# A change to a kernel

A Trainium2 kernel in raw Bass. Each change is traced through the code before it is run; then its result is given, and at the end why.

## The inputs

From the reference program:

~~~python
kernel_name = 'mk_decoder_preln_d2_seqx_r4_01ad80'
~~~

The reference program's inputs, by name, type and shape:

~~~text
x: float32 [2, 1024, 256]
ctx_768: float32 [2, 77, 192]
mask_BxS2_bf1: bool [2, 77]
L0_attn_w_qkv: float32 [768, 256]
L0_attn_w_proj: float32 [256, 256]
L0_xattn_Wq: float32 [256, 256]
L0_xattn_Wk: float32 [192, 256]
L0_xattn_Wv: float32 [192, 256]
L0_xattn_Wo: float32 [256, 256]
L0_ffn_Wg: float32 [256, 8]
L0_ffn_bg: float32 [8]
L0_ffn_We: float32 [8, 256, 256]
L0_ffn_be: float32 [8, 256]
L1_attn_Wi: float32 [256, 256]
L1_attn_bi: float32 [256]
L1_attn_Wh: float32 [256, 256]
L1_attn_bh: float32 [256]
L1_xattn_wq: float32 [256, 256]
L1_xattn_bq: float32 [256]
L1_xattn_wk: float32 [192, 256]
L1_xattn_bk: float32 [256]
L1_xattn_wv: float32 [192, 256]
L1_xattn_bv: float32 [256]
L1_xattn_wo: float32 [256, 256]
L1_xattn_bo: float32 [256]
L1_ffn_router_w: float32 [16, 256]
L1_ffn_correction_bias: float32 [16]
L1_ffn_gate_w: float32 [16, 256, 64]
L1_ffn_up_w: float32 [16, 256, 64]
L1_ffn_down_w: float32 [16, 64, 256]
L1_ffn_shared_gate_w: float32 [512, 256]
L1_ffn_shared_up_w: float32 [512, 256]
L1_ffn_shared_down_w: float32 [256, 512]
~~~

## The kernel

This version passes the check below. Parts that the changes do not touch are left out, as marked.

~~~python
from contextlib import ExitStack
import numpy as np
import concourse.bass as bass
from concourse import mybir
F32 = mybir.dt.float32
BF16 = mybir.dt.bfloat16
F16 = mybir.dt.float16
F32R = mybir.dt.float32r
U8 = mybir.dt.uint8
ALU = mybir.AluOpType
ACT = mybir.ActivationFunctionType
AX = mybir.AxisListType
P = 128
B, S, D = 2, 1024, 256
# ... lines 15 to 17 left out
HG = 4
# ... lines 19 to 29 left out
MH = HID // P
MS = 512 // P
class Prog:
    def __init__(self, nc, ctx):
        self.nc, self.ctx, self.stage = nc, ctx, ""
        self.sems = []
    def sb(self, name, shape, dt=F32, ctx=None):
        return (ctx or self.ctx).enter_context(self.nc.sbuf_tensor(self.stage + name, shape, dt))
    def sem(self, name):
        self.sems.append(self.nc.alloc_semaphore(name=name))
# ... lines 40 to 48 left out
def constants(g):
# ... lines 50 to 58 left out
    zeroed, filled = g.sem("zeroed"), g.sem("filled")
    with nc.Block() as block:
        @block.vector
        def _(v):
            for t, value in ((g.ident, 0.0), (g.identb, 0.0), (g.mask_qk, 0.0), (g.mask_kq, 0.0), (g.neg_half, -0.5),
                             (g.tie8, 1.0), (g.tie16, 1.0), (g.sel_pair, 0.0)):
                v.memset(t[:], value).then_inc(zeroed, 1)
        @block.gpsimd
        def _(pool):
            pool.wait_ge(zeroed, 8)
            for t in (g.ident, g.identb):
                pool.affine_select(out=t[:], in_=t[:], compare_op=ALU.not_equal, fill=1.0, base=0,
                                   pattern=[[-1, P]], channel_multiplier=1).then_inc(filled, 1)
            pool.affine_select(out=g.mask_qk[:], in_=g.mask_qk[:], compare_op=ALU.is_ge, fill=-BIG, base=0,
                               pattern=[[-1, P]], channel_multiplier=1).then_inc(filled, 1)
            pool.affine_select(out=g.mask_kq[:], in_=g.mask_kq[:], compare_op=ALU.is_ge, fill=-BIG, base=0,
                               pattern=[[1, P]], channel_multiplier=-1).then_inc(filled, 1)
            for t, e in ((g.tie8, E0), (g.tie16, E1)):
                pool.affine_select(out=t[:], in_=t[:], compare_op=ALU.is_ge, fill=0.0, base=-1,
                                   pattern=[[1, e], [-1, e]], channel_multiplier=0).then_inc(filled, 1)
            for n in range(2):
                pool.affine_select(out=g.sel_pair[:].rearrange("p m (a i) -> p m a i", a=2),
                                   in_=g.sel_pair[:].rearrange("p m (a i) -> p m a i", a=2),
                                   compare_op=ALU.not_equal, fill=1.0, base=-QD * n,
                                   pattern=[[-2, MH - MS], [-1, 2], [0, 64]], channel_multiplier=1).then_inc(filled, 1)
                pool.wait_ge(filled, 7 + n)
class Rehearsal:
    def __init__(self):
        self.waits, self.signals = [], []
    def wait_ge(self, sem, count):
        self.waits.append((sem, count))
    def then_inc(self, sem, by):
        self.signals.append((sem, by))
        return self
    def issue(self, *args, **kwargs):
        return self
    matmul = transpose = activation = tensor_tensor = tensor_scalar = scalar_tensor_tensor = issue
    tensor_copy = tensor_reduce = reciprocal = memset = bn_stats = bn_aggr = dma_start = issue
    def result(self):
        waits, signals = self.waits, self.signals
        self.waits, self.signals = [], []
        return waits, signals
class Kind:
    def __init__(self, engine, name, count, cost, rank, after, opens=None, closes=None, chain=None, behind=None):
        self.engine, self.name, self.count, self.cost, self.rank, self.after = engine, name, count, cost, rank, after
        self.opens, self.closes, self.chain, self.behind = opens, closes, chain, behind
        self.next, self.waits, self.ready = 0, None, None
SEEN = {"pe": 0.18, "act": 0.10, "v": 0.06, "pool": 0.15, "sp": 2.0}
PERIOD = 0.79
LATE0 = 0.3
# ... lines 109 to 114 stand in the diff
        self.order = {e: [] for e in SEEN}
        self.bank_of, self.freed = {}, {}
        self.log = []
    def add(self, engine, name, count, cost, rank, after=None, **more):
        if not callable(cost):
            cost = (lambda value: lambda i: value)(cost)
        self.kinds.append(Kind(engine, name, count, cost, rank, SEEN[engine] if after is None else after, **more))
    def make(self, programs, trial):
        reached = {}
# ... lines 124 to 131 stand in the diff
                k.waits, k.signals = trial[k.engine].result()
            t = 0.0
            for sem, count in k.waits:
                times = reached.get(sem.name, ())
                if len(times) < count:
                    return None
                t = max(t, times[count - 1])
            return t
        def expected(e):
            if last_chain is None:
                return None
            start, phase = last_chain
            ahead = [(k.chain(k.next) - phase - 1e-6) % PERIOD for k in by_engine[e] if k.chain and k.next < k.count]
            return start + min(ahead) if ahead else None
        left = sum(k.count for k in self.kinds)
        guarded = True
        while left:
# ... lines 149 to 154 stand in the diff
                    if k.ready is None:
                        k.ready = ready_at(k)
                        if k.ready is None:
                            continue
                    at = max(free[e], k.ready)
                    if k.opens and k.opens(k.next) is not None:
# ... lines 161 to 174 stand in the diff
                guarded = False
                continue
            guarded = True
            if best is None:
                held = [key for key, b in self.bank_of.items() if b not in [r[1] for r in idle] and
                        all(self.bank_of[x] != b for x in list(self.bank_of)[list(self.bank_of).index(key) + 1:])]
                raise ValueError(f"no order found, held {held}: " + ", ".join(
                    f"{k.name} {k.next} of {k.count}" for k in self.kinds if k.next < k.count))
            (at, _, _), k, cost = best
            i, e = k.next, k.engine
            if k.opens and k.opens(i) is not None:
                room = min(idle, key=lambda b: b[0])
# ... lines 187 to 192 stand in the diff
            for n, (sem, by) in enumerate(k.signals):
                after = k.after[n] if isinstance(k.after, tuple) else k.after
                times = reached.setdefault(sem.name, [])
                times += [max(at + cost + after, times[-1] if times else 0.0)] * by
            if k.closes and k.closes(i) is not None:
                sem = k.signals[-1][0]
                idle.append((at + cost + SEEN[e], self.bank_of[k.closes(i)], (sem, len(reached[sem.name]))))
            if k.chain:
                last_chain = (at, k.chain(i))
# ... lines 202 to 217 stand in the diff
NK = S // (2 * P)
MIDDLE = 5 * HALF
MIDDLE_INPUTS = 2 * (MIDDLE // HALF + 1)
TC = 4
CW = TC * P
QW = 2 * P
ROWS = 3 * DH
PARTS = [(0, 0), (0, 1), (1, 0)]
VW = DH + 1
VP = H * VW + QD - VW
NR = MH - MS
MASKED = -65504.0
def tile_of(j):
    c, i, b = j // TC, j // 2 % 2, j % 2
    return c, i, b, b * (S // P) + 2 * c + i
def column(j):
    _, i, b, _ = tile_of(j)
    return P * (2 * b + i)
def both(h):
    return slice(h, h + S // P + 1, S // P)
def halves(o):
    return o[:, 0:D].rearrange("p (k n) -> p k n", k=KD)
class Stage:
    def __init__(self, g, ctx, name, banks, late):
        self.g, self.ctx, self.name, self.nc = g, ctx, name, g.nc
        g.stage = name
        self.plan = Plan(range(len(banks)), late)
        self.banks = banks
        self.ops = {e: {} for e in SEEN}
    def sb(self, name, shape, dt=F32):
        return self.g.sb(name, shape, dt, ctx=self.ctx)
    def sems(self, name, names):
        return {k: self.g.sem(f"{self.name}{name}_{k}") for k in names.split()}
    def add(self, engine, name, op, count, cost, rank, after=None, **more):
        self.ops[engine][name] = op
        self.plan.add(engine, name, count, cost, rank, after, **more)
    def bank(self, *key):
        return self.banks[self.plan.bank_of.get(key, 0)]
    def take(self, pe, *key):
        if self.plan.freed.get(key):
            pe.wait_ge(*self.plan.freed[key])
        return self.bank(*key)
    def run(self, last):
        trial = {e: Rehearsal() for e in SEEN}
        self.plan.make(self.ops, trial)
        order, ops = self.plan.order, self.ops
        with self.nc.Block() as block:
            @block.sync
            def _(sp):
                for name, i in order["sp"]:
                    ops["sp"][name](sp, i)
                for sem, count in last:
                    sp.wait_ge(sem, count)
            @block.tensor
            def _(pe):
                for name, i in order["pe"]:
                    ops["pe"][name](pe, i)
            @block.scalar
            def _(act):
                for name, i in order["act"]:
                    ops["act"][name](act, i)
            @block.vector
            def _(v):
                for name, i in order["v"]:
                    ops["v"][name](v, i)
            @block.gpsimd
            def _(pool):
                for name, i in order["pool"]:
                    ops["pool"][name](pool, i)
class ChunkNorm:
    def __init__(self, st, name, first, end, ready, rank, ring=1, behind=None):
        self.st, self.g, self.name, self.first, self.ready, self.ring = st, st.g, name, first, ready, ring
# ... lines 290 to 294 left out
        r2 = lambda step: lambda h: rank(first + 2 * h) + step
        st.add("v", name + "_sums", self.sums, n, 0.42, r(0.1))
        st.add("v", name + "_moments", self.moments, n, 0.17, r(0.2))
        st.add("v", name + "_eps", self.eps, n // 2, 0.17, r2(0.3))
        st.add("pool", name + "_power", self.power, n // 2, 1.1, r2(0.4))
        st.add("v", name + "_normalise", self.normalise, n, 0.49, r(0.5))
        st.add("pe", name + "_turn", self.turn, n, 0.25, r(0.6), opens=lambda i: (name, i), behind=behind)
    def sums(self, v, i):
        t = tile_of(self.first + i)[3]
        if self.ready(i):
            v.wait_ge(*self.ready(i))
        v.bn_stats(self.g.bn[:, t, :], self.g.x[:, t, :]).then_inc(self.s["sums"], 1)
    def moments(self, v, i):
        t = tile_of(self.first + i)[3]
        v.wait_ge(self.s["sums"], i + 1)
        v.bn_aggr(self.g.mv[:, t, :], self.g.bn[:, t, :]).then_inc(self.s["moments"], 1)
    def eps(self, v, h):
        t = both(self.first // 2 + h)
        v.wait_ge(self.s["moments"], 2 * h + 2)
        v.tensor_scalar(self.g.ve[:, t], self.g.mv[:, t, 1], EPS, None, ALU.add).then_inc(self.s["eps"], 1)
    def power(self, pool, h):
        t = both(self.first // 2 + h)
        pool.wait_ge(self.s["eps"], h + 1)
        pool.tensor_tensor(self.g.rs[:, t], self.g.ve[:, t], self.g.neg_half[:, 0:B], ALU.pow).then_inc(self.s["power"], 1)
    def normalise(self, v, i):
        t = tile_of(self.first + i)[3]
        v.wait_ge(self.s["power"], i // 2 + 1)
        if i >= self.ring:
            v.wait_ge(self.s["turned"], i - self.ring + 1)
        v.tensor_scalar(self.xn[:, i % self.ring], self.g.x[:, t, :], self.g.mv[:, t, 0:1], self.g.rs[:, t:t + 1],
                        ALU.subtract, ALU.mult).then_inc(self.s["xn"], 1)
    def turn(self, pe, i):
        o = self.st.take(pe, self.name, i)
        pe.wait_ge(self.s["xn"], i + 1)
        for k in range(KD):
            last = pe.transpose(o[:, k * P:(k + 1) * P], self.xn[:, i % self.ring, k * P:(k + 1) * P], self.g.ident[:])
        last.then_inc(self.s["turned"], 1)
    def bank(self, i):
        return halves(self.st.bank(self.name, i))
class Recurrence:
    def __init__(self, st, w, first, end, norm, xT, rank):
        self.st, self.g, self.w, self.first, self.end, self.xT, self.norm = st, st.g, w, first, end, xT, norm
        self.s = st.sems("rnn", "started hi_ready full_ready lo_ready summed zeroed injected")
        self.pieces = [(parity, m, k) for parity in range(2) for m in range(KD) for k in range(KD + 1)]
        self.piece_at = {HALF * (h - 1) + 16 + 8 * i + (1 - parity): (h, parity, m, k, i)
                         for h in range(2, NH) for i, (parity, m, k) in enumerate(self.pieces)}
        self.clear_at = {HALF * (h - 1) + 2 + parity: (h, parity) for h in range(2, NH) for parity in range(2)}
# ... lines 342 to 347 stand in the diff
        st.add("v", "sub", self.sub, n - (end == S), lambda i: 0.161 + 0.25 * (first + i in self.clear_at),
               lambda i: rank, after=0.054, chain=lambda i: 0.275)
        st.add("pe", "hi", self.hi, n - self.fresh, 0.213, lambda i: rank, chain=lambda i: 0.226)
        st.add("pe", "lo", self.lo, n - self.fresh,
               lambda i: 0.117 + 0.27 * (first + i + self.fresh in self.piece_at), lambda i: rank, after=0.177,
               chain=lambda i: 0.49)
    def of_step(self, t):
        return (self.g.b0, self.g.b1)[t % 2][:].rearrange("p (m b t) -> p m b t", m=KD, b=B)
    def z(self, t):
        return self.of_step(t)[:, :, :, t // 2 % P]
    def inject(self, pe, h, parity, m, k, first=False):
        o = self.of_step(parity)[:, m, :, 64 * (h % 2):64 * (h % 2) + 64]
        if k < KD:
            x = self.xT[:, h % 3, k].rearrange("p b (t two) -> p b t two", two=2)[:, :, :, parity]
            return pe.matmul(o, self.w.wil[:, k, m * P:(m + 1) * P], x, start=first, stop=False, skip_group_check=True)
        return pe.matmul(o, self.w.bsum[0:1, m * P:(m + 1) * P],
                         self.w.lift_row[0:1, :].rearrange("p (b t) -> p b t", b=B),
                         start=False, stop=True, skip_group_check=True)
    def start(self, pe, _):
        pe.wait_ge(self.norm.s["stored"], 4)
        pe.wait_ge(self.w.s["lifted"], 1)
        pe.wait_ge(self.w.s["b_in"], 1)
        pe.wait_ge(self.w.s["row_in"], 1)
        for h in range(2):
            for parity, m, k in self.pieces:
                last = self.inject(pe, h, parity, m, k, first=h == 0 and m == 0 and k == 0)
        last.then_inc(self.s["started"], 1)
    def product(self, pe, t, a, part, k, m):
        return pe.matmul(self.z(t)[:, m], self.w.whp[:, a, k, m * P:(m + 1) * P],
                         self.g.hp16[:, (t - 1) % 2, part, k, :], start=False, stop=True, skip_group_check=True)
    def hi(self, pe, i):
        t = self.first + i + self.fresh
        if t == 1:
            pe.wait_ge(self.w.s["w_lo"], 1)
        if t - 2 in self.clear_at and t - 2 >= self.first:
            h, parity = self.clear_at[t - 2]
            pe.wait_ge(self.s["zeroed"], 2 * (h - 2) + parity + 1 - self.cleared_before)
        if t > self.first:
            pe.wait_ge(self.s["hi_ready"], t - self.first)
        for k in range(KD):
# ... lines 388 to 393 stand in the diff
            pe.wait_ge(self.s["lo_ready"], t - self.first)
        for k in range(KD):
            for m in range(KD):
                last = self.product(pe, t, 0, 1, k, m)
        last.then_inc(self.s["summed"], 1)
        if t in self.piece_at:
            h, parity, m, k, at = self.piece_at[t]
            pe.wait_ge(self.norm.s["stored"], 2 * h + 2 - self.norm.first)
            last = self.inject(pe, h, parity, m, k)
            if at == len(self.pieces) - 1:
                last.then_inc(self.s["injected"], 1)
    def tanh(self, act, i):
        t = self.first + i
        if t == 0:
            act.wait_ge(self.s["started"], 1)
        else:
            act.wait_ge(self.s["summed"], i + 1 - self.fresh)
        if self.fresh and t >= 4 * HALF and t % HALF == 0:
            act.wait_ge(self.back, 2 * (t // HALF - 4) + 2)
        act.activation(self.g.hp16[:, t % 2, 0], self.z(t), ACT.Tanh, scale=1 / LIFT).then_inc(self.s["hi_ready"], 1)
        act.activation(self.g.hist[:, :, :, t % (4 * HALF)], self.z(t), ACT.Tanh, scale=1 / LIFT
                       ).then_inc(self.s["full_ready"], 1)
    def sub(self, v, i):
        t = self.first + i
        v.wait_ge(self.s["full_ready"], i + 1)
        v.tensor_tensor(self.g.hp16[:, t % 2, 1], self.g.hist[:, :, :, t % (4 * HALF)], self.g.hp16[:, t % 2, 0],
                        ALU.subtract).then_inc(self.s["lo_ready"], 1)
        if t in self.clear_at:
            h, parity = self.clear_at[t]
            v.memset(self.of_step(parity)[:, :, :, 64 * (h % 2):64 * (h % 2) + 64], 0.0).then_inc(self.s["zeroed"], 1)
    def store_input(self, act, i):
        j = self.norm.first + i
        h, b = j // 2, j % 2
        act.wait_ge(self.norm.s["turned"], i + 1)
        if self.fresh and h in (3, 4):
            act.wait_ge(self.s["started"], 1)
        if self.fresh and h >= 5:
            act.wait_ge(self.s["injected"], h - 4)
        act.activation(self.xT[:, h % 3, :, b, :], self.norm.bank(i), ACT.Copy).then_inc(self.norm.s["stored"], 1)
class AddHistory:
    def __init__(self, st, rnn, first, end, rank):
        self.st, self.g, self.rnn, self.first = st, st.g, rnn, first
        self.s = st.sems("back", "turned xup")
        st.add("pe", "back", self.turn, end - first, 0.25, lambda i: rank(first + i), opens=lambda i: ("back", i))
        st.add("v", "hx", self.update, end - first, 0.43, lambda i: rank(first + i) + 0.05, closes=lambda i: ("back", i))
    def turn(self, pe, i):
        o = self.st.take(pe, "back", i)
# ... lines 441 to 444 left out
        at = HALF * (h % 4)
        for k in range(KD):
            last = pe.transpose(o[:, k * P:(k + 1) * P], self.g.hist[:, k, b, at:at + P], self.g.ident[:])
# ... lines 448 to 453 left out
class Merge:
    def __init__(self, st, name, chunks, wo, summed, rank, bo=None, one_row=None, w_in=None):
        self.st, self.g, self.name, self.wo, self.bo, self.one_row, self.summed = st, st.g, name, wo, bo, one_row, summed
# ... lines 457 to 470 left out
        st.add("pe", name + "_turn", self.turn, TC * n, 0.25, t(0.41), opens=lambda j: (name + "b", j),
               behind=[(name + "_y", lambda j: self.K * (j - 1))])
# ... lines 473 to 532 left out
class Projection:
    def __init__(self, st, name, blocks, xT, norm, w_in, block, rank):
        self.st, self.name, self.M, self.xT, self.norm, self.w_in, self.block = st, name, blocks, xT, norm, w_in, block
# ... lines 536 to 538 left out
        M = blocks
        r = lambda step: lambda n: rank(n // M) + step
        st.add("pe", name + "_make", self.make, NK * M * B * KD, 0.43, lambda i: rank(i // (M * B * KD)) + 0.09,
               opens=lambda i: (name, i // (B * KD)) if i % (B * KD) == 0 else None,
               behind=[(norm.name + "_turn", lambda i: TC * (i // (M * B * KD) + 1))])
# ... lines 544 to 587 left out
class SelfAttention:
    def __init__(self, st, w, ln, xT, rank):
        self.st, self.g, self.w, self.rank = st, st.g, w, rank
# ... lines 591 to 613 left out
        self.items.sort(key=lambda item: item[0])
# ... lines 615 to 642 left out
        st.add("pe", "self_scores", self.scores, len(self.score_items), self.score_cost,
               lambda i: of_block(self.score_items[i][0]) + 0.3, opens=lambda i: ("self_s", i),
               behind=[("self_values", lambda i: self.score_items[i][0] - 1)])
# ... lines 646 to 683 left out
    def load_k(self, sp, c):
# ... lines 685 to 688 left out
        for b in range(B):
            for p in range(2):
                for r, (_, part) in enumerate(PARTS):
                    row = 64 * p + DH * r
                    at = CW * c + QW * b
                    sp.dma_start(self.ks[row:row + DH, b, :, QW * c:QW * c + QW],
                                 self.g.k_scr[part, :, at:at + QW].rearrange("(r p d) t -> p d r t", p=2, d=DH)[p]
# ... lines 696 to 700 left out
    def first_pass(self, pe, i):
# ... lines 702 to 706 left out
        for e in range(heads):
            h = head + e
            at = P * n * e
            diagonal = self.is_diagonal(i)
            last = pe.matmul(o[:, at:at + P * n], self.qs[:, h, column(j):column(j) + P],
                             self.ks[:, b, h // 2, P * first:P * first + P * n], start=True, stop=not diagonal)
            if diagonal:
                last = pe.matmul(o[:, at + P * n - P:at + P * n], self.g.identb[:], self.g.mask_qk[:], start=False, stop=True)
# ... lines 715 to 774 left out
    def values(self, pe, n):
# ... lines 776 to 783 left out
        for e in range(HG):
            at = VW * (HG * hg + e)
            last = pe.matmul(o[QD * e:QD * e + QD, QW * b + first:QW * b + QW], self.va[:, b * (S // P) + kb, at:at + QD],
                             self.pr[:, n % 2, e, first:QW], start=kb == 0, stop=kb == 2 * c + 1,
                             tile_position=(0, QD * e), skip_group_check=True)
        last.then_inc(self.s["pv"], 1)
class CrossAttention:
    def __init__(self, st, name, w, ln, xT, scr, rank, first=None):
        self.st, self.g, self.name, self.w, self.rank = st, st.g, name, w, rank
# ... lines 793 to 805 left out
        st.add("pool", name + "_fill", self.fill, 3, 3.0, lambda i: early(i) + 100, behind=first)
# ... lines 807 to 824 left out
        st.add("pe", name + "_scores", self.scores, 2 * len(self.units), 0.23, lambda i: of_unit(i // 2) + 0.3,
               opens=lambda i: (name + "s", i), behind=[(name + "_values", lambda i: i // 2 - 1)])
# ... lines 827 to 969 left out
    def values(self, pe, u):
# ... lines 971 to 976 left out
        for e in range(HG):
            at = VW * (HG * hg + e)
            last = pe.matmul(o[QD * e:QD * e + QD, QW * b:QW * b + QW], self.vc[0:M2, b, at:at + QD],
                             self.pr[0:M2, u % 2, e, :], start=True, stop=True, tile_position=(0, QD * e),
                             skip_group_check=True)
        last.then_inc(self.s["pv"], 1)
class LinearExperts:
    STEPS = 13
    def __init__(self, st, w, ln, xT, rank):
        self.st, self.g, self.w, self.ln, self.xT = st, st.g, w, ln, xT
# ... lines 987 to 990 left out
        self.s = st.sems("lin", "gates chain gexp wT wTkept made bias mixed")
        r = lambda step: lambda c: rank(c) + step
        S_ = self.STEPS
        st.add("pe", "lin_gates", self.gates, 2 * NH, 0.2, lambda j: rank(j // TC) + 0.1,
               opens=lambda j: ("lin_gates", j // TC) if j % TC == 0 else None,
               behind=[("n4_turn", lambda j: TC * (j // TC + 1))])
# ... lines 997 to 1001 left out
        st.add("pe", "lin_make", self.make, 2 * NH * E0 * KD, 0.43, lambda i: rank(i // (E0 * KD * TC)) + 0.2,
               opens=lambda i: ("lin", i // (2 * KD)) if i % (2 * KD) == 0 else None,
               behind=[("lin_turn", lambda i: i // (E0 * KD * TC) + 1), ("lin_bias", lambda i: i // (E0 * KD))])
        st.add("pe", "lin_bias", self.bias, 2 * NH, 0.43, lambda j: rank(j // TC) + 0.21, opens=lambda j: ("lin_b", j),
               behind=[("lin_make", lambda j: E0 * KD * j)])
# ... lines 1007 to 1013 left out
    def gates(self, pe, j):
# ... lines 1015 to 1019 left out
        at = E0 * (column(j) // P)
        acc(pe, o[:, at:at + E0], [(self.xT[:, k, column(j):column(j) + P], self.w.wg[:, k, :]) for k in range(KD)]
            ).then_inc(self.s["gates"], 1)
    def route(self, v, i):
# ... lines 1024 to 1031 left out
        if i:
            v.wait_ge(self.s["chain"], i)
        self.route_step(v, c, step).then_inc(self.s["chain"], 1)
# ... lines 1035 to 1064 left out
    def exp(self, act, c):
        act.wait_ge(self.s["chain"], self.STEPS * c + 9)
        act.activation(self.gate[:], self.gate[:], ACT.Exp).then_inc(self.s["gexp"], 1)
    def turn(self, pe, c):
        o = self.st.take(pe, "lin_w", c)
        pe.wait_ge(self.s["chain"], self.STEPS * (c + 1))
# ... lines 1071 to 1093 left out
    def mix(self, v, i):
# ... lines 1095 to 1103 left out
        v.wait_ge(self.s["chain"], self.STEPS * (j // TC + 1))
# ... lines 1105 to 1108 left out
class GatedExperts:
    STEPS = 32
    def __init__(self, st, w, ln, rank, out):
        self.st, self.g, self.w, self.ln = st, st.g, w, ln
# ... lines 1113 to 1123 left out
        self.s = st.sems("gat", "xh xl logits ex chain cT cph cpl cleared made th sv hm spread hc down fx stored")
# ... lines 1125 to 1133 left out
        st.add("pe", "gat_logits", self.logits, TC * n, 0.5, of_tile(0.06),
               opens=lambda j: ("gat_logits", j // TC) if j % TC == 0 else None,
               behind=[(ln.name + "_turn", lambda j: TC * (j // TC + 1))])
# ... lines 1137 to 1143 left out
        st.add("pe", "gat_make", self.make, n * MH * 12, 0.228, lambda i: rank(i // (12 * MH)) + 0.2,
               opens=lambda i: ("gat", i // 6) if i % 6 == 0 else None,
               behind=[("gat_down", lambda i: TC * (i // 12 - 2))])
# ... lines 1147 to 1149 left out
        st.add("pe", "gat_spread", self.spread, n * NR, 0.22, lambda i: rank(i // NR) + 0.22,
               opens=lambda i: ("gat_s", i),
               behind=[("gat_make", lambda i: 12 * (MH * self.routed[i][0] + self.routed[i][1] + 1))])
# ... lines 1153 to 1165 left out
    def keep_low(self, v, j):
        v.wait_ge(self.s["xh"], j + 1)
        at = column(j)
        v.tensor_tensor(self.xl[:, :, at:at + P], self.ln.bank(j), self.xh[:, :, at:at + P], ALU.subtract
                        ).then_inc(self.s["xl"], 1)
    def logits(self, pe, j):
# ... lines 1172 to 1176 left out
        at, p = column(j), column(j) // P
        acc(pe, o[:, E1 * p:E1 * p + E1],
            [(x[:, k, at:at + P], wt[:, k, :])
             for x, wt in ((self.xh, self.w.wr_hi), (self.xh, self.w.wr_lo), (self.xl, self.w.wr_hi))
             for k in range(KD)]).then_inc(self.s["logits"], 1)
    def exp(self, act, c):
        act.wait_ge(self.s["logits"], TC * (c + 1))
        if c:
            act.wait_ge(self.s["chain"], self.STEPS * (c - 1) + 1)
        act.activation(self.ex[:], self.st.bank("gat_logits", c)[:, 0:TC * E1].rearrange("p (t e) -> p t e", e=E1),
                       ACT.Exp, scale=-1.0).then_inc(self.s["ex"], 1)
    def route(self, v, i):
# ... lines 1189 to 1195 left out
        if i:
            v.wait_ge(self.s["chain"], i)
        self.route_step(v, step).then_inc(self.s["chain"], 1)
# ... lines 1199 to 1255 left out
    def turn_comb(self, pe, c):
        o = self.st.take(pe, "gat_c", c)
        pe.wait_ge(self.s["chain"], self.STEPS * (c + 1))
# ... lines 1259 to 1273 left out
    def make(self, pe, i):
        c, m = self.blocks[i // 12]
        j, at = i // 6 % 2, i % 6
        o = self.st.bank("gat", i // 6)
        if at == 0:
# ... lines 1279 to 1281 left out
        wt, x = ((self.w.w_hi[j], self.xh), (self.w.w_lo[j], self.xh), (self.w.w_hi[j], self.xl))[at // KD]
        k = at % KD
        last = pe.matmul(o[:], wt[:, k, m * P:(m + 1) * P], x[:, k, :], start=at == 0, stop=at == 5)
        if at == 5:
# ... lines 1286 to 1301 left out
        v.scalar_tensor_tensor(out=self.hT[:, i % 3, :], in0=self.th[:, i % 3, :], scalar=0.5,
                               in1=self.st.bank("gat", 2 * i + 1)[:], op0=ALU.mult, op1=ALU.mult
                               ).then_inc(self.s["hm"], 1)
    def spread(self, pe, i):
        c, m = self.routed[i]
        o = self.st.take(pe, "gat_s", i)
        pe.wait_ge(self.s["cpl"], c + 1)
        pe.matmul(o[:], self.g.sel_pair[0:QD + E1, m - MS, :], self.cps[0:QD + E1, :], start=True, stop=True
                  ).then_inc(self.s["spread"], 1)
    def weigh(self, v, i):
        c, m = self.routed[i]
        n = MH * c + m
        v.wait_ge(self.s["hm"], n + 1)
        v.wait_ge(self.s["spread"], i + 1)
        v.tensor_tensor(self.hT[:, n % 3, :], self.hT[:, n % 3, :], self.st.bank("gat_s", i)[:], ALU.mult
                        ).then_inc(self.s["hc"], 1)
    def down(self, pe, i):
        c, m, p = i // (MH * TC), i // TC % MH, i % TC
        n = MH * c + m
        o = self.st.bank("gat_d", c, p // 2)
        if m == 0 and p % 2 == 0:
            o = self.st.take(pe, "gat_d", c, p // 2)
        if i == 0:
            pe.wait_ge(*self.w.w_in)
        if p == 0 and m < MS:
            pe.wait_ge(self.s["hm"], n + 1)
        if p == 0 and m >= MS:
            pe.wait_ge(self.s["hc"], NR * c + m - MS + 1)
        last = pe.matmul(o[:, D * (p % 2):D * (p % 2) + D], self.hT[:, n % 3, P * p:P * p + P], self.w.wd[:, m, :],
                         start=m == 0 and p % 2 == 0, stop=m == MH - 1, skip_group_check=True)
        if p == TC - 1:
            last.then_inc(self.s["down"], 1)
    def update(self, v, j):
        x, p = self.g.x[:, tile_of(j)[3], :], column(j) // P
        v.wait_ge(self.s["down"], MH * (j // TC + 1))
        v.tensor_tensor(x, self.st.bank("gat_d", j // TC, p // 2)[:, D * (p % 2):D * (p % 2) + D], x, ALU.add
                        ).then_inc(self.s["fx"], 1)
    def store(self, sp, h):
        sp.wait_ge(self.s["fx"], 2 * h + 2)
        sp.dma_start(self.ov[:, both(h), :], self.g.x[:, both(h), :]).then_inc(self.s["stored"], 16)
class Weights:
    pass
def recurrence_weights(g, st, a):
    w = Weights()
    w.wil, w.whp = g.sb("wil", [P, KD, D]), g.sb("whp", [P, 2, KD, D], F16)
    w.bsum, w.lift_row = g.sb("bsum", [1, D]), g.sb("lift_row", [1, P])
    w.s = st.sems("rw", "wi_in wh_in bias_in lifted w_hi w_lo b_in row_in")
# ... lines 1349 to 1355 stand in the diff
        w.s = st.sems("w", "w_in wo_in va_ones qs_zeros ks_ones ctx_in q_in mask8_in mask_in mask_neg rows experts_in")
        x_in = [g.sem(f"f_x_in{c}") for c in range(NK)]
        xT1, xT2, xT4, xT3 = sb("xT1", [P, KD, CW]), sb("xT2", [P, KD, CW]), sb("xT4", [P, KD, CW]), g.xT3
        w.wqkv, w.wo = sb("wqkv", [P, KD, 3 * D]), sb("wo", [P, KD, D])
        w.zero_row = sb("zero_row", [1, CW], F16)
        wx = Weights()
        wx.wq, wx.wo = sb("x_wq", [P, KD, D]), sb("x_wo", [P, KD, D])
        wx.bq = wx.bv = wx.bo = wx.one_row = None
        wx.ones16, wx.mask_neg = sb("ones16", [1, M2], F16), sb("mask_neg", [1, B * M2], F16)
        mask8, mask_row = sb("mask8", [P, B * M2], U8), sb("mask_row", [P, B * M2])
        wx.mask_row, wx.zero_row = mask_row, w.zero_row
        wx.ctx_in, wx.q_in = (w.s["ctx_in"], 48), (w.s["q_in"], 32)
        wx.mask_in, wx.rows_in = (w.s["mask_in"], 1), (w.s["rows"], 2)
        we = Weights()
        we.wg, we.we, we.be, we.bg = sb("wg", [P, KD, E0]), sb("we", [P, KD, E0 * D]), sb("be", [E0, D]), sb("bg", [P, E0])
        we.experts_in = (w.s["experts_in"], 16 * (3 + KD))
        def rank(base):
            return lambda c: 1000 * c + base
        def tile_rank(base):
            return lambda j: 1000 * (j // TC) + base
        ln1 = ChunkNorm(st, "n1", 0, 2 * NH, lambda i: (x_in[i // TC], 32), tile_rank(0), ring=2,
                        behind=[("qk_make", lambda i: 16 * (i // TC)), ("self_v", lambda i: KD * TC * (i // TC))])
        attn = SelfAttention(st, w, ln1, xT1, rank(10))
        ln2 = ChunkNorm(st, "n2", 0, 2 * NH, lambda i: (attn.merge.s["xup"], i + 1), tile_rank(20),
                        behind=[("xq_make", lambda i: 8 * (i // TC))])
        early = attn.pr[:].rearrange("p a h n -> p (a h n)")
        wx.wk = early[0:CK, 0:2 * D].rearrange("p (k n) -> p k n", k=2)
        wx.wv = early[0:CK, 2 * D:4 * D].rearrange("p (k n) -> p k n", k=2)
        wx.cT = early[0:CK, 4 * D:4 * D + 2 * B * M2].rearrange("p (k n) -> p k n", k=2)
        cross = CrossAttention(st, "x", wx, ln2, xT2, (g.qx_scr, g.kx_scr), rank(30), [("n1_power", lambda i: 2)])
        early_x = cross.pr[:].rearrange("p a h n -> p (a h n)")
        wi = early_x[:, 0:KD * D].rearrange("p (k n) -> p k n", k=KD)
        wh = early_x[:, KD * D:2 * KD * D].rearrange("p (k n) -> p k n", k=KD)
        bb = early_x[0:1, 2 * KD * D:2 * KD * D + 2 * D].rearrange("p (k n) -> p k n", k=2)
        ln4 = ChunkNorm(st, "n4", 0, 2 * NH, lambda i: (cross.merge.s["xup"], i + 1), tile_rank(40),
                        behind=[("lin_make", lambda i: E0 * KD * TC * (i // TC))])
        experts = LinearExperts(st, we, ln4, xT4, rank(50))
        ln3 = ChunkNorm(st, "n3", 0, MIDDLE_INPUTS, lambda i: (experts.s["mixed"], (E0 + 1) * (i + 1)), tile_rank(60))
        rnn = Recurrence(st, rw, 0, MIDDLE, ln3, xT3, -5000)
        rnn.back = AddHistory(st, rnn, 0, 2 * TC, tile_rank(2900)).s["turned"]
        def load_x(sp, c):
            src = a["x"].rearrange("(t p) d -> p t d", p=P)
            for b in range(B):
                at = b * (S // P) + 2 * c
                sp.dma_start(g.x[:, at:at + 2, :], src[:, at:at + 2, :]).then_inc(x_in[c], 16)
        def load(sp, i):
            if i == 0:
# ... lines 1403 to 1447 left out
        def prepare(v, i):
# ... lines 1449 to 1453 left out
                v.tensor_tensor(rw.bsum[:], bb[:, 0, :], bb[:, 1, :], ALU.add).then_inc(rw.s["b_in"], 1)
            if i == 2:
                v.wait_ge(rw.s["w_hi"], 1)
                v.scalar_tensor_tensor(out=rw.whp[:, 1], in0=wh, scalar=LIFT, in1=rw.whp[:, 0], op0=ALU.mult,
                                       op1=ALU.subtract).then_inc(rw.s["w_lo"], 1)
        def lift(act, _):
            act.wait_ge(rw.s["wh_in"], 16)
            act.activation(rw.whp[:, 0], wh, ACT.Copy, scale=LIFT).then_inc(rw.s["w_hi"], 1)
        def store1(act, i):
            c = i // TC
            act.wait_ge(ln1.s["turned"], i + 1)
            if c:
                act.wait_ge(attn.proj.s["made"], 2 * KD * c)
                act.wait_ge(attn.s["vmade"], TC * c)
            act.activation(xT1[:, :, column(i):column(i) + P], ln1.bank(i), ACT.Copy).then_inc(ln1.s["stored"], 1)
        def store2(act, i):
            c = i // TC
            act.wait_ge(ln2.s["turned"], i + 1)
            if c:
                act.wait_ge(cross.proj.s["made"], KD * c)
            act.activation(xT2[:, :, column(i):column(i) + P], ln2.bank(i), ACT.Copy).then_inc(ln2.s["stored"], 1)
        def store4(act, i):
            c = i // TC
            act.wait_ge(ln4.s["turned"], i + 1)
            if c:
                act.wait_ge(experts.s["made"], TC * E0 // 2 * c)
                act.wait_ge(experts.s["gates"], TC * c)
            act.activation(xT4[:, :, column(i):column(i) + P], ln4.bank(i), ACT.Copy).then_inc(ln4.s["stored"], 1)
        def guard_self(act):
            act.wait_ge(cross.s["kmade"], KD)
            act.wait_ge(cross.s["vmade"], B)
        def guard_cross(act):
            act.wait_ge(rw.s["lifted"], 1)
            act.wait_ge(rw.s["b_in"], 1)
            act.wait_ge(rw.s["w_lo"], 1)
        attn.guard, cross.guard = guard_self, guard_cross
        st.add("sp", "load_x", load_x, NK, 1.3, lambda c: -4000 + 1000 * c * (c < 2) + 300 * c, after=5.0)
        st.add("sp", "load", load, 6, 2.0, lambda i: -3900 + 100 * i, after=5.0)
        st.add("pool", "fill", fill, 6, lambda i: (0.3, 7.0, 7.0, 7.0, 0.3, 0.5)[i], lambda i: -3000 + i,
               behind=[("n1_power", lambda i: 2)])
        st.add("v", "fill_v", fill_v, 3, lambda i: (5.0, 0.3, 0.3)[i], lambda i: -3000 + i)
        st.add("v", "prepare", prepare, 3, 0.4, lambda i: -2000 + i)
        st.add("act", "lift", lift, 1, 0.5, lambda i: -2000)
        st.add("act", "n1_store", store1, 2 * NH, 0.35, tile_rank(0.7), closes=lambda i: ("n1", i))
        st.add("act", "n2_store", store2, 2 * NH, 0.35, tile_rank(20.7), closes=lambda i: ("n2", i))
        st.add("act", "n4_store", store4, 2 * NH, 0.35, tile_rank(40.7), closes=lambda i: ("n4", i))
        st.add("act", "n3_store", rnn.store_input, MIDDLE_INPUTS, 0.35, tile_rank(60.7), closes=lambda i: ("n3", i))
# ... lines 1501 to 1507 stand in the diff
        w = Weights()
        w.s = st.sems("w", "ctx_in q_in rows w_in whole_in whole_split wr_split")
        wx = Weights()
        wx.wq, wx.wo, wx.wk, wx.wv = sb("wq", [P, KD, D]), sb("wo", [P, KD, D]), sb("wk", [CK, 2, D]), sb("wv", [CK, 2, D])
        wx.cT, wx.bq, wx.bk = sb("cT", [CK, 2, B * M2]), sb("bq", [P, KD]), sb("bk", [P, KD])
        wx.bv, wx.bo, wx.one_row = sb("bv", [P, D]), sb("bo", [1, D]), sb("one_row", [1, P])
        wx.ones16, wx.zero_row = sb("ones16", [1, M2], F16), sb("zero_row", [1, CW], F16)
        wx.ctx_in, wx.q_in, wx.rows_in, wx.mask_in = (w.s["ctx_in"], 80), (w.s["q_in"], 64), (w.s["rows"], 3), None
        w.w_hi = [sb(f"w_hi{j}", [P, KD, HID], F32R) for j in range(2)]
        w.w_lo = [sb(f"w_lo{j}", [P, KD, HID], F32R) for j in range(2)]
        w.wd, w.work = sb("wd", [P, MH, D]), sb("work", [P, 6, CW])
        w.wr, w.cb = sb("wr", [P, KD, E1]), sb("cb", [P, E1])
        w.wr_hi, w.wr_lo = sb("wr_hi", [P, KD, E1], F32R), sb("wr_lo", [P, KD, E1], F32R)
        w.w_in = (w.s["w_in"], 48)
        whole = w.work[:].rearrange("p a n -> p (a n)").rearrange("p (k n) -> p k n", k=KD)
        xT5 = sb("xT5", [P, KD, CW])
        def rank(base):
            return lambda c: 1000 * c + base
        def tile_rank(base):
            return lambda j: 1000 * (j // TC) + base
        ln3 = ChunkNorm(st, "n3", MIDDLE_INPUTS, 2 * NH, lambda i: None, lambda j: -6000 if j < MIDDLE_INPUTS + 2 else 150 * j)
        rnn = Recurrence(st, rw, MIDDLE, S, ln3, g.xT3, -5000)
        history = AddHistory(st, rnn, 2 * TC, 2 * NH, tile_rank(-500))
        def ready5(i):
            return None if i < 2 * TC else (history.s["xup"], i - 2 * TC + 1)
        ln5 = ChunkNorm(st, "n5", 0, 2 * NH, ready5, tile_rank(10), ring=2,
                        behind=[("xq_make", lambda i: 8 * (i // TC))])
        cross = CrossAttention(st, "x", wx, ln5, xT5, (g.qx_scr, g.kx_scr), rank(30))
        cross.guard = None
        ln6 = ChunkNorm(st, "n6", 0, 2 * NH, lambda i: (cross.merge.s["xup"], i + 1), tile_rank(40),
                        behind=[("gat_make", lambda i: 12 * MH * (i // TC))])
        experts = GatedExperts(st, w, ln6, rank(50), out)
        def load(sp, i):
            if i == 0:
                sp.dma_start(wx.cT[:], a["ctxT"].rearrange("(k p) n -> p k n", p=CK)).then_inc(w.s["ctx_in"], 16)
                sp.dma_start(wx.wk[:], a["L1_xattn_wk"].rearrange("(k p) n -> p k n", p=CK)).then_inc(w.s["ctx_in"], 16)
                sp.dma_start(wx.wv[:], a["L1_xattn_wv"].rearrange("(k p) n -> p k n", p=CK)).then_inc(w.s["ctx_in"], 16)
                sp.dma_start(wx.bv[:], a["L1_xattn_bv"].partition_broadcast(P)).then_inc(w.s["ctx_in"], 16)
                with nc.allow_non_contiguous_dma("256 biases"):
                    sp.dma_start(wx.bk[:], a["L1_xattn_bk"].rearrange("(k p) -> p k", p=P)).then_inc(w.s["ctx_in"], 16)
            if i == 1:
                with nc.allow_non_contiguous_dma("256 biases"):
                    sp.dma_start(wx.bq[:], a["L1_xattn_bq"].rearrange("(k p) -> p k", p=P)).then_inc(w.s["q_in"], 16)
                sp.dma_start(wx.wq[:], a["L1_xattn_wq"].rearrange("(k p) n -> p k n", p=P)).then_inc(w.s["q_in"], 16)
                sp.dma_start(wx.bo[:], a["L1_xattn_bo"].partition_broadcast(1)).then_inc(w.s["q_in"], 16)
                sp.dma_start(wx.wo[:], a["L1_xattn_wo"].rearrange("(k p) n -> p k n", p=P)).then_inc(w.s["q_in"], 16)
# ... lines 1554 to 1598 left out
        st.run([(experts.s["stored"], 16 * NH)])
def decoder(nc, a, out):
    with ExitStack() as ctx:
        g = Prog(nc, ctx)
        g.b0, g.b1, g.b2, g.b3, g.b4, g.b5, g.b6, g.b7 = (
            ctx.enter_context(nc.psum_tensor(f"b{i}", [P, 512], F32)) for i in range(8))
# ... lines 1605 to 1651 left out
~~~

## The check

Each version is built for the chip and then run in the instruction-level simulator with its race detector on. The run must end, and the outputs must be finite and agree with the reference within bounds. A version can fail by a data race, a semaphore race, a deadlock, NaN or inf, wrong values, a read of memory that it has not written, or a refusal by the build. The simulator fills memory that was never written with NaN and refuses most reads of bytes that still belong to an earlier tile. The race detector takes semaphore waits and drains, with what follows from them, as order. Queue order serves between TensorE's matmuls and transposes, except in the row-tile case below; on another engine it does not order a compute instruction's write after an earlier compute instruction's read, whatever the distance. It also counts as data races, when nothing orders them, two engines on one PSUM bank and 32-partition quadrant, reads included; two matmuls from different row tiles of one tiling mode into one bank and quadrant; and two Pool instructions in which different Q7 cores both read or both write the same 16 partitions, the cores being counted from each operand's start partition. A wait on an engine's compute instruction covers its earlier compute instructions. Most reads of SBUF or PSUM bytes last written under another tensor's name are refused, padding included.

## Change 1, to the kernel above

~~~diff
--- before.py
+++ after.py
@@ -109,6 +109,9 @@
 LATE1 = 0.06
 PATIENCE = 6.0
 FULL_CLOCK = 2300
+LEAST_GAP = 0.1
+BURST_STEPS = 32
+BURST = 1.7
 class Plan:
     def __init__(self, banks, late):
         self.kinds, self.banks, self.late = [], list(banks), late
@@ -124,8 +127,13 @@
         idle = [(0.0, b, None) for b in self.banks]
         free = {e: 0.0 for e in SEEN}
         by_engine = {e: [k for k in self.kinds if k.engine == e and k.count] for e in SEEN}
-        placed = {k.name: k for k in self.kinds}
+        by_name = {k.name: k for k in self.kinds}
         last_chain = None
+        run = [0.0]
+        def burst(k):
+            if not k.chain or k.name != "hi" or k.next % BURST_STEPS != BURST_STEPS - 1:
+                return 0.0
+            return max(0.0, BURST - (free["pe"] - run[0]))
         def ready_at(k):
             if k.waits is None:
                 programs[k.engine][k.name](trial[k.engine], k.next)
@@ -149,6 +157,7 @@
             best = None
             for e in SEEN:
                 due = expected(e) if guarded else None
+                more = max((burst(k) for k in by_engine[e] if k.next < k.count), default=0.0)
                 for k in by_engine[e]:
                     if k.next == k.count:
                         continue
@@ -161,14 +170,14 @@
                         if not idle:
                             continue
                         at = max(at, min(idle, key=lambda b: b[0])[0])
-                    if any(placed[name].next < need(k.next) for name, need in k.behind or ()):
+                    if any(by_name[name].next < need(k.next) for name, need in k.behind or ()):
                         continue
                     cost = k.cost(k.next)
                     if due is not None and not k.chain and at < due + 0.4:
-                        slack = self.late + max(0.0, at - k.ready - PATIENCE) * 0.1
+                        slack = max(self.late + max(0.0, at - k.ready - PATIENCE) * 0.1, more)
                         if at + cost > due + slack:
                             continue
-                    key = (at, 0 if k.chain else 1, k.rank(k.next))
+                    key = (at, 0 if k.chain and not burst(k) else 1, k.rank(k.next))
                     if best is None or key < best[0]:
                         best = (key, k, cost)
             if best is None and guarded:
@@ -187,6 +196,18 @@
                 idle.remove(room)
                 self.bank_of[k.opens(i)] = room[1]
                 self.freed[k.opens(i)] = room[2]
+            if e == "pe":
+                gap = at - free[e] if last_chain and by_name["hi"].next else 0.0
+                if gap > LEAST_GAP or burst(k) > LEAST_GAP and by_name["hi"].next:
+                    if gap > LEAST_GAP:
+                        run[0] = free[e]
+                    more = burst(k) if gap <= LEAST_GAP else max(0.0, BURST - gap) * (burst(k) > 0)
+                    at += more
+                    self.order[e].append(("idle", int((max(gap, 0.0) + more) * FULL_CLOCK // 64) * 64))
+                elif gap > 0.05:
+                    run[0] = at
+                if k.chain:
+                    run[0] = at + cost
             self.order[e].append((k.name, i))
             self.log.append((at, cost, e, k.name, i))
             free[e] = at + cost
@@ -202,16 +223,6 @@
             k.next, k.waits, k.ready = i + 1, None, None
             left -= 1
         return free
-    def fill_gaps(self, least):
-        mine = sorted((entry for entry in self.log if entry[2] == "pe"), key=lambda entry: entry[0])
-        filled = []
-        for now, then in zip(mine, mine[1:] + [None]):
-            filled.append((now[3], now[4]))
-            if then and then[3] in ("hi", "lo") and then[4]:
-                gap = then[0] - now[0] - now[1]
-                if gap > least:
-                    filled.append(("idle", int(gap * FULL_CLOCK // 64) * 64))
-        self.order["pe"] = filled
 LIFT = 64.0
 HALF = P
 NH = S // HALF
@@ -342,6 +353,7 @@
         self.cleared_before = sum(t < first for t in self.clear_at)
         n = end - first
         self.fresh = first == 0
+        st.ops["pe"]["idle"] = self.idle
         if self.fresh:
             st.add("pe", "start", self.start, 1, 6.0, lambda i: rank)
         st.add("act", "tanh", self.tanh, n, 0.14, lambda i: rank, after=(0.086, 0.135), chain=lambda i: 0.0)
@@ -388,6 +400,11 @@
             for m in range(KD):
                 self.product(pe, t, 0, 0, k, m)
                 self.product(pe, t, 1, 0, k, m)
+    def idle(self, pe, columns):
+        for at in range(0, columns, 512):
+            pe.matmul(self.g.b7[:, 0:min(512, columns - at)], self.w.whp[:, 0, 0, 0:P],
+                      self.w.whp[:].rearrange("p a k n -> p (a k n)")[:, 0:min(512, columns - at)],
+                      start=True, stop=True, skip_group_check=True)
     def lo(self, pe, i):
         t = self.first + i + self.fresh
         if t > self.first:
@@ -1349,7 +1366,7 @@
     return w
 def first_stage(g, a):
     with ExitStack() as ctx:
-        st = Stage(g, ctx, "f_", (g.b2, g.b3, g.b4, g.b5, g.b6, g.b7), LATE0)
+        st = Stage(g, ctx, "f_", (g.b2, g.b3, g.b4, g.b5, g.b6), LATE0)
         nc, sb = g.nc, st.sb
         rw = g.rw = recurrence_weights(g, st, a)
         w = Weights()
@@ -1501,7 +1518,7 @@
         st.run([])
 def second_stage(g, a, out):
     with ExitStack() as ctx:
-        st = Stage(g, ctx, "s_", (g.b2, g.b3, g.b4, g.b5, g.b6, g.b7), LATE1)
+        st = Stage(g, ctx, "s_", (g.b2, g.b3, g.b4, g.b5, g.b6), LATE1)
         nc, sb = g.nc, st.sb
         rw = g.rw
         rw.s = {}
~~~

### Trace

1. The hunks, in order.
- New constants `LEAST_GAP`, `BURST_STEPS`, `BURST`; planner only.
- `placed` renamed `by_name`; `run` and `burst(k)` added, non-zero only for kind "hi" at `k.next % 32 == 31`.
- `more` widens `slack`; the sort key demotes a bursting chain kind. This alters queue order.
- On "pe", `("idle", columns)` entries are appended to `self.order["pe"]` before the chosen instruction.
- `fill_gaps` removed.
- `st.ops["pe"]["idle"] = self.idle` registered in `Recurrence`.
- New `idle`: matmuls write PSUM `g.b7`, read SBUF `w.whp`; no wait, no increment.
- Both stages lose `b7`: five planned banks (`b2` to `b6`) instead of six.

2. The rename and the removal. The only printed use of `placed` is the `behind` line, which now reads `by_name`. `Stage.run` calls `self.plan.make` and then reads `self.plan.order`; it has no call of `fill_gaps`. The passing version had no "idle" op for it to emit. It held no waits. `by_name["hi"]` exists in both stages, since each builds a `Recurrence` that adds "hi".

3. Is the idle operand legal? `whp` is `[P, 2, KD, D]` F16. With D = 256 and `halves` splitting D into KD pieces of P, KD = 2, so the flattened row is 2·2·256 = 1024 elements. The moving slice is at most `0:512`, which is `a = 0`, `k = 0, 1`, that is `whp[:, 0]` exactly. The stationary `whp[:, 0, 0, 0:P]` is 128×128 F16, the same form `product` uses. The output is at most 512 fp32 columns of `b7`, one bank, the limit the Trainium skill states in "PSUM — Partial Sum Buffer". `start=True, stop=True` overwrites, so no unwritten PSUM is accumulated onto.

4. Column counts. An entry needs `gap > 0.1` or `burst(k) > 0.1`. With gap 0.11: 0.11·2300 = 253, `// 64` gives 3, so 192 columns, one matmul. With a full burst 1.7: 3910 `// 64` = 61, 3904 columns, seven matmuls of 512 and one of 320. The second condition has `gap <= LEAST_GAP`, so `more = burst(k) > 0.1`, at least 230, so 192 columns. Every slice is non-empty and inside both tensors.

5. Who writes `whp[:, 0]` before the first idle read? `lift`: `act.activation(rw.whp[:, 0], wh, ACT.Copy, scale=LIFT).then_inc(rw.s["w_hi"], 1)`. Then `prepare` at `i == 2` waits `w_hi >= 1` and writes `whp[:, 1]`, incrementing `w_lo`. `hi` at `t == 1` waits `w_lo >= 1`.
Could an idle stand on the TensorE queue before that wait? The gap is `0.0` unless `last_chain and by_name["hi"].next`. The condition parses as `gap > LEAST_GAP or (burst(k) > LEAST_GAP and by_name["hi"].next)`. `k.next` advances only at the end of a placement, so while "hi" 0 itself is placed, `.next` is 0 and no idle is emitted. Every idle therefore follows "hi" 0 in `order["pe"]`. In the first stage `fresh` is true, "hi" 0 is `t = 1`, and its `pe.wait_ge(self.w.s["w_lo"], 1)` holds back all later TensorE instructions. The order is `lift` → `w_hi` → `prepare` → `w_lo` → TensorE.

6. Second stage. `rw = g.rw`, and `whp` was allocated through `g.sb` on the outer context, so it is the same tensor under the same name, already read by `product` in this stage. The printed code has no further write to `whp`; idle is a reader beside readers on the same engine.

7. Who else touches `b7`? `Stage.bank` returns `self.banks[...]`, which no longer includes `b7`; the fallback index 0 is `b2`. `Recurrence` uses `b0` and `b1`. Within the printed lines only idle takes `b7` as an operand. All idle writes are TensorE, full 128 rows, one row tile, so queue order serves between them. Lines 1605 to 1651 are left out; the printed lines give no second user.

8. Neighbours on TensorE. An idle may fall between the pieces of an open accumulation, such as `gat_make` at = 2 and 3, or `hi` and `lo` of one step. Its `start=True` clears written-bits only in its own bank, per the same PSUM page, so `b0`, `b1` and the planned banks keep their bits. The operands of the next matmul are passed in each call, so the change of weights affects no sum. Tiled matmuls in `values` (`tile_position=(0, QD * e)`) write other banks. Idle increments nothing, so every semaphore count keeps its value: `summed` still reaches `i + 1` at "lo" i, `hi_ready` at "tanh" i. Idle waits for nothing, so it closes no cycle.

9. Five banks: can the planner fail with "no order found"? A kind that opens is skipped by `if not idle: continue`; if nothing is placeable, the unguarded retry runs and then the `ValueError`. Long holders in the second stage: `gat_d` holds two banks per chunk (`p // 2` = 0, 1) across all MH values of m. `gat` holds two per block (`i // 6`, used as `2 * i + 1` and its partner), `gat_s` one. That is 2 + 2 + 1 = 5. `spread` stands behind the finished `gat_make` of its block; the multiply into `hT` reads the `gat` bank and does not wait for `spread`, while `weigh` waits for `hm` then `spread`. So the `gat` banks can drain with no new bank, which frees room for `gat_s`. `gat_make` stands behind `gat_down` at `TC * (i // 12 - 2)`, which bounds its lead: block 2 needs 0 downs, block 3 needs 4. A jam needs all five banks held by units that each need a sixth; the `closes` lines of `gat`, the attentions and `Merge` are left out, so that count cannot be completed here.

10. Bank reuse under the tighter ring. On closing, `idle.append` records `(sem, len(reached[sem.name]))`; on opening, `self.freed` stores it and `take` does `pe.wait_ge(*self.plan.freed[key])`. This holds for any bank count: with five banks, openings one to five have `None`, and any reuse waits for the closer's increment. Example: `store1` closes ("n1", i) with `stored` = i + 1, and the next opener waits for that value.

11. Changed order. Could correctness rest on the old queue order? The planner places an item only once its rehearsed waits have been reached, `ready_at` returning `None` otherwise, so any produced order is free of wait cycles. `behind` constraints are kept. The printed buffers carry their own waits: `normalise` on `turned`, `store_input` on `started` and `injected`, `hi` on `zeroed`, `tanh` on `self.back`. One implicit pair is `sub` reading `hp16[:, t % 2, 0]` under `full_ready`, which covers the earlier activation of the same engine. `tanh` t+2 rewrites it after `summed`, which follows `lo_ready` from `sub` t+1; this chain is independent of placement. The waits of the omitted attention and expert bodies are not printed.

12. Weighing. No printed line gives a certain fault. The riskiest new access is idle's read of `whp[:, 0]`, which is closed by the `by_name["hi"].next` guard together with `pe.wait_ge(self.w.s["w_lo"], 1)`. The remaining risks, in the order they would be met, are a planner refusal with five banks at build, then a race exposed by the new order in omitted code. Both are possible only, and neither follows from the printed lines. The idle results are never read, so outputs should be unchanged. The forecast is a pass.

Verdict before the run: it passes the check (chance of passing: 77 in 100).

### Result

The version failed with a data race.

~~~text
PsumBankConflict: PSUM bank conflict (core 0): Activation READ(b0) and the earlier PE WRITE(b0) both use PSUM bank 0, partitions 0-31, and nothing orders them: the earlier instruction is PE instruction #1584 and engine Activation is only synchronized with PE instructions through #1568.
Prior Instruction I-2971 :  PE Matmult out=[dt.float32@b0_set+272:[[512, 128], [128, 2]]] in=[dt.float16@hp16_set+10:[[16, 128], [1, 2]], dt.float16@f_whp_set+896:[[1024, 128], [1, 128]]] start_tensor_calc=False stop_tensor_calc=True tile_size=(128, 128) tile_position=(0, 0) 
Current Instruction I-17064 : ACT Activation wait:S[f_rnn_summed]>=32 out=[dt.float16@hp16_set:[[16, 128], [1, 4]]] in=[dt.float32@b0_set+16:[[512, 128], [128, 4]], 0, 0.015625, 0] func=ActivationFunctionType.Tanh  update:S[f_rnn_hi_ready]++1
~~~

## Trying a fix

Activation's wait `f_rnn_summed>=32` belongs to `tanh` at t = 32, which reads column 16 of `b0`. PE #1584 writes `b0`+272 with weights at 896 = 512+256+128 (a, k, m = 1) and history slot 1, part 0: the last product of `hi` 31, also t = 32. So `lo` 31 raised `summed` to 32 by #1568, before `hi` 31; eight idle matmuls plus eight products give the distance of 16. The changed key `0 if k.chain and not burst(k) else 1` demotes `hi` at `k.next % 32 == 31`, while `lo` keeps 0 and wins when both have the same `at`. Formerly equal ranks left `hi`, added first, in front. The repair tried here orders `hi` i before `lo` i; a `behind` on `lo` does so in both stages and keeps the burst.

~~~diff
--- before.py
+++ after.py
@@ -363,5 +363,5 @@
         st.add("pe", "lo", self.lo, n - self.fresh,
                lambda i: 0.117 + 0.27 * (first + i + self.fresh in self.piece_at), lambda i: rank, after=0.177,
-               chain=lambda i: 0.49)
+               chain=lambda i: 0.49, behind=[("hi", lambda i: i + 1)])
     def of_step(self, t):
         return (self.g.b0, self.g.b1)[t % 2][:].rearrange("p (m b t) -> p m b t", m=KD, b=B)
~~~

With `behind`, the planner refuses `lo` i until "hi" has advanced to i + 1, so `summed` again covers every product of its step. Apart from `w_lo` at `t == 1`, which does not depend on `lo`, `hi` i needs only results of earlier steps, so the edge closes no cycle, and both kinds have the same count in each stage. Semaphore counts and memory stay as they are. The remaining risks are a second user of `b7` or an order in left-out code, exposed by five banks and the wider slack. Chance of passing: 85 in 100.

The patched version passed the check.

The run confirms the cause: with `hi` i queued before `lo` i the message is gone and no second fault shows; nothing was run on a chip. The `behind` entry cures the fault in both stages, adds no semaphore and gives up no part of the change. In "eight idle matmuls plus eight products", the eight products follow from `hi`; the idle count fits but is inferred, since no message prints its columns.

## Why change 1 failed

`hi` increments nothing, so `tanh` is ordered after it only while `lo`, which increments `summed`, stands later on the queue. That suffices because matmuls complete in program order (the Trainium skill, "TensorE: Matmul & The Clock Gate"). Before the change only the planner's choice kept this: `hi` is ready no later than `lo` of its step, and a tie went to `hi`, the kind added first. On a chip `tanh` could read a sum lacking the `hi` products, and an overlap raises `PSUM_COLLISION`.

The trace in hindsight. Step 1 noted "the sort key demotes a bursting chain kind. This alters queue order", but no step evaluated the key for `hi` against `lo`. Step 11 asked the right question and closed it with "The printed buffers carry their own waits". That is false for `self.z(t)`: `lo` waits only on `lo_ready` before it increments `summed`, and has no link to `hi` of the same step. Step 8 spoke of an idle between "`hi` and `lo` of one step", assuming that order. It checked that `summed` keeps its count, not what the count covers.

All of it was printed: `hi` has no `then_inc`, the `st.add` of `lo` had no `behind`, and at `i = 31`, while `burst(k)` is above zero, the keys `(at, 1, rank)` of `hi` and `(at, 0, rank)` of `lo` put `lo` first on a tie. Step 12 was therefore wrong to look for a race from the new order only "in omitted code", and its "neither follows from the printed lines" is false for the race.

The column counts of step 4 recount correctly. The planner refusal with five banks, raised in step 9, did not occur; the patched version keeps five banks too.

To carry over. When a change alters a planner's priority or tie-break, list every instruction that increments no semaphore and is covered only by a later instruction on its queue. Evaluate the new key for each such pair, at equal start times and wherever the covered instruction may now start later, and look for a constraint that forces the order.
